# A change to a kernel

A Trainium2 kernel in Tile for eight cores. Each change is traced through the code before it is run; then its result is given, and at the end why.

## The inputs

From the reference program:

~~~python
kernel_name = 'mk_adaln_d1_jaxref_r8_7e6d00'
_drawn_inputs = setup_float32
def setup_float32(seed: int=0):
    np.random.seed(seed)
    _w = jnp.asarray
    def _L0_attn_setup():
        import jax, jax.numpy as jnp
        import numpy as np
        B, S, D = (8, 256, 128)
        EPS = 1e-07
        def _loc_weights(steps):
            idx = jnp.arange(steps)
            location = jnp.abs(idx[None, :] - idx[:, None]).astype(jnp.float32)
            lw = 1.0 / (location + EPS) * (location != 0).astype(jnp.float32)
            return lw
        key = jax.random.key(0)
        kx, kw = jax.random.split(key)
        x = jax.random.normal(kx, (B, S, D), dtype=jnp.float32)
        limit = float(np.sqrt(6.0 / (D + D)))
        W = jax.random.uniform(kw, (D, D), dtype=jnp.float32, minval=-limit, maxval=limit)
        b = jnp.zeros((D,), dtype=jnp.float32)
        return {'x': x, 'W': W, 'b': b}
    _L0_attn_in = _L0_attn_setup()
    def _L0_ffn_setup():
        import jax, jax.numpy as jnp
        import numpy as np
        D_MODEL, D_FF, N_EXPERTS, TOP_K = (128, 512, 8, 2)
        BATCH, SEQ = (2, 256)
        key = jax.random.key(0)
        ks = jax.random.split(key, 10)
        s = 0.02
        return {'x': jax.random.normal(ks[0], (BATCH, SEQ, D_MODEL), jnp.float32), 'Wg': jax.random.normal(ks[1], (D_MODEL, N_EXPERTS), jnp.float32) * s, 'W1': jax.random.normal(ks[2], (N_EXPERTS, D_MODEL, D_FF), jnp.float32) * s, 'b1': jnp.zeros((N_EXPERTS, D_FF), jnp.float32), 'W2': jax.random.normal(ks[3], (N_EXPERTS, D_FF, D_MODEL), jnp.float32) * s, 'b2': jnp.zeros((N_EXPERTS, D_MODEL), jnp.float32), 'Ws1': jax.random.normal(ks[4], (D_MODEL, D_FF), jnp.float32) * s, 'bs1': jnp.zeros((D_FF,), jnp.float32), 'Ws2': jax.random.normal(ks[5], (D_FF, D_MODEL), jnp.float32) * s, 'bs2': jnp.zeros((D_MODEL,), jnp.float32)}
    _L0_ffn_in = _L0_ffn_setup()
    _L0_c = _w((lambda *s: np.random.randn(*s).astype(np.float32) * 0.05)(8, 128))
    _L0_wmod = _w((lambda *s: np.random.randn(*s).astype(np.float32) * 0.05)(128, 6 * 128) * 128 ** (-0.5))
    _d = {'L0_attn_x': _L0_attn_in['x'], 'L0_attn_W': _L0_attn_in['W'], 'L0_attn_b': _L0_attn_in['b'], 'L0_ffn_Wg': _L0_ffn_in['Wg'], 'L0_ffn_W1': _L0_ffn_in['W1'], 'L0_ffn_b1': _L0_ffn_in['b1'], 'L0_ffn_W2': _L0_ffn_in['W2'], 'L0_ffn_b2': _L0_ffn_in['b2'], 'L0_ffn_Ws1': _L0_ffn_in['Ws1'], 'L0_ffn_bs1': _L0_ffn_in['bs1'], 'L0_ffn_Ws2': _L0_ffn_in['Ws2'], 'L0_ffn_bs2': _L0_ffn_in['bs2'], 'L0_c': _L0_c, 'L0_wmod': _L0_wmod}
    _x0 = _d['L0_attn_x']
    _d['L0_attn_x'] = jax.random.normal(jax.random.fold_in(jax.random.key(0), 1), (8, 1024, 128), dtype=_x0.dtype)
    del _x0
    return _d
def setup_float32(seed=0):
    import zlib
    import numpy as np
    out = dict(_drawn_inputs(seed))
    spreads = {'L0_attn_b': (0.0, 0.8),
     'L0_ffn_b1': (0.0, 0.8),
     'L0_ffn_b2': (0.0, 0.462),
     'L0_ffn_bs1': (0.0, 0.8),
     'L0_ffn_bs2': (0.0, 0.336)}
    factors = {'L0_attn_W': 8.0,
     'L0_ffn_Wg': 2.872,
     'L0_ffn_W1': 5.207,
     'L0_ffn_W2': 4.073,
     'L0_ffn_Ws1': 3.706,
     'L0_ffn_Ws2': 2.849}
    for name, (base, spread) in spreads.items():
        noise = np.random.default_rng([zlib.crc32(name.encode()), seed]).standard_normal(out[name].shape)
        drawn = base * np.exp(spread * noise) if base else spread * noise
        out[name] = jnp.asarray(drawn.astype(out[name].dtype))
    for name, factor in factors.items():
        out[name] = (out[name] * factor).astype(out[name].dtype)
    return out
def setup_inputs():
    return {k: jnp.asarray(v).astype(jnp.bfloat16) for k, v in setup_float32(0).items()}
~~~

## The kernel

This version passes the check below.

~~~python
from contextlib import ExitStack
from itertools import chain
import ml_dtypes
import numpy as np
import concourse.bass as bass
from concourse import mybir
from concourse.libnrt import (
    PhysicalAddress,
    get_dma_mask_from_physical,
    logical_to_physical_core_id,
)
F32 = mybir.dt.float32
BF = mybir.dt.bfloat16
I32 = mybir.dt.int32
ALU = mybir.AluOpType
AF = mybir.ActivationFunctionType
ET = mybir.EngineType
EIGHT = ("core_a", "core_b", "hbm")
def input_shard_spec():
    return {"L0_attn_x": (EIGHT, None, None), "L0_c": (EIGHT, None)}
def kernel(tc, ins, outs):
    nc = tc.nc
    out = outs[0]
    x, W, b = ins["L0_attn_x"], ins["L0_attn_W"], ins["L0_attn_b"]
    Wg, W1, b1 = ins["L0_ffn_Wg"], ins["L0_ffn_W1"], ins["L0_ffn_b1"]
    W2, b2 = ins["L0_ffn_W2"], ins["L0_ffn_b2"]
    Ws1, bs1 = ins["L0_ffn_Ws1"], ins["L0_ffn_bs1"]
    Ws2, bs2 = ins["L0_ffn_Ws2"], ins["L0_ffn_bs2"]
    c, wmod = ins["L0_c"], ins["L0_wmod"]
    P = 128
    J = 8
    E = 8
    NQ = 4
    V, G, A, T = nc.vector, nc.gpsimd, nc.scalar, nc.tensor
    with ExitStack() as st:
        cp = st.enter_context(tc.tile_pool(name="const", bufs=1))
        wk = st.enter_context(tc.tile_pool(name="work", bufs=2))
        dp = st.enter_context(tc.tile_pool(name="dram", bufs=2, space=bass.MemoryType.DRAM))
        ps = st.enter_context(tc.tile_pool(name="psum", bufs=2, space=bass.MemoryType.PSUM))
        A.preload_act_table(AF.Tanh)
        K = 2 * J - 1
        dist = np.abs(8 * (np.arange(P)[:, None, None] - np.arange(P)[None, None, :])
                      - (np.arange(K)[None, :, None] - 7)).astype(np.float32)
        table = np.zeros((P, K + 2, P), np.float32)
        table[:, 2:] = (np.float32(1) / (dist + np.float32(1e-7))) * (dist != 0)
        table[:, 0] = np.eye(P)
        table[:, 1] = -np.eye(P)
        cdram = nc.inline_tensor(table.astype(ml_dtypes.bfloat16), name="loc_table")
        cst = cp.tile([P, K + 2, P], BF, name="cst")
        ident, negI = cst[:, 0, :], cst[:, 1, :]
        xt = cp.tile([P, J, P], BF, name="xt")
        xv = x[0].rearrange("(p j) d -> p j d", j=J)
        ccol = cp.tile([P, 1], BF, name="ccol")
        wm = cp.tile([P, 768], BF, name="wm")
        Wsb = cp.tile([P, P], BF, name="Wsb")
        bcol = cp.tile([P, 1], BF, name="bcol")
        nc.sync.dma_start(out=xt[:, 0:4, :], in_=xv[:, 0:4, :])
        nc.scalar.dma_start(out=ccol[:], in_=c.rearrange("o d -> d o"), allow_slow_non_contiguous=True)
        nc.scalar.dma_start(out=wm[:], in_=wmod[:, :])
        nc.sync.dma_start(out=xt[:, 4:8, :], in_=xv[:, 4:8, :])
        nc.sync.dma_start(out=cst[:, 0:11, :], in_=cdram[:, 0:11, :])
        nc.scalar.dma_start(out=Wsb[:], in_=W[:, :])
        nc.scalar.dma_start(out=bcol[:], in_=b.rearrange("(d o) -> d o", o=1), allow_slow_non_contiguous=True)
        nc.sync.dma_start(out=cst[:, 11:, :], in_=cdram[:, 11:, :])
        W1r = cp.tile([P, E + 1, 512], BF, name="W1r")
        W2r = cp.tile([P, E + 1, 4, P], BF, name="W2r")
        Wgr = cp.tile([P, E], BF, name="Wgr")
        b1r = cp.tile([1, E + 1, 512], BF, name="b1r")
        b2r = cp.tile([E + 1, P], BF, name="b2r")
        nc.sync.dma_start(out=Wgr[:], in_=Wg[:, :])
        nc.sync.dma_start(out=W1r[:, 0, :], in_=Ws1[:, :])
        nc.sync.dma_start(out=b1r[:, 0:1, :], in_=bs1.rearrange("(a b f) -> a b f", a=1, b=1))
        nc.sync.dma_start(out=b1r[:, 1:, :], in_=b1.rearrange("(a e) f -> a e f", a=1))
        nc.sync.dma_start(out=W1r[:, 1:5, :], in_=W1[0:4].rearrange("e d f -> d e f"))
        nc.sync.dma_start(out=W1r[:, 5:9, :], in_=W1[4:8].rearrange("e d f -> d e f"))
        nc.sync.dma_start(out=W2r[:, 0, :, :], in_=Ws2.rearrange("(k f) d -> f k d", f=P))
        nc.sync.dma_start(out=b2r[0:E, :], in_=b2[:, :])
        nc.sync.dma_start(out=b2r[E:E + 1, :], in_=bs2.rearrange("(a f) -> a f", a=1))
        for e in range(0, E, 4):
            nc.sync.dma_start(out=W2r[:, 1 + e:5 + e, :, :].rearrange("f e k d -> f (e k) d"),
                              in_=W2[e:e + 4].rearrange("e (k f) d -> f (e k) d", f=P))
        ones = cp.tile([P, P], F32, name="ones")
        zer = cp.tile([P, P], F32, name="zer")
        V.memset(ones[:], 1.0)
        V.memset(zer[:], 0.0)
        mhalf = cp.tile([P, 4], F32, name="mhalf")
        V.memset(mhalf[:], -0.5)
        identf = cp.tile([P, P], F32, name="identf")
        G.affine_select(out=identf[:], in_=ones[:], pattern=[[-1, P]], compare_op=ALU.is_equal,
                        fill=0.0, base=0, channel_multiplier=1)
        sel = cp.tile([E, E, P], BF, name="sel")
        G.tensor_copy(out=sel[:], in_=identf[0:E, 0:E].unsqueeze(2).to_broadcast([E, E, P]))
        M1 = cp.tile([P, P], F32, name="M1")
        G.affine_select(out=M1[:, 0:127], in_=zer[:, 0:127], pattern=[[0, 127]], compare_op=ALU.not_equal,
                        fill=-1.0, base=-127, channel_multiplier=1)
        G.memset(M1[:, 127:128], 0.0)
        G.tensor_tensor(out=M1[:, 0:127], in0=M1[:, 0:127], in1=identf[:, 0:127], op=ALU.add)
        e127 = cp.tile([1, P], BF, name="e127")
        V.memset(e127[:], 0.0)
        V.memset(e127[:, 127:128], 1.0)
        iota8 = cp.tile([P, E], F32, name="iota8")
        G.iota(out=iota8[:], pattern=[[1, E]], base=0, channel_multiplier=0,
               allow_small_or_imprecise_dtypes=True)
        n2s, cms = [], []
        for i in range(2):
            n2 = cp.tile([P, 2, P], F32, name=f"n2_{i}")
            G.memset(n2[:, :, P - 1:P], 1.0)
            n2s.append(n2)
            cm = cp.tile([P, 2, E + 2], BF, name=f"cm_{i}")
            G.memset(cm[:], 1.0)
            cms.append(cm)
        th = cp.tile([P, 1], F32, name="th")
        A.activation(out=th[:], in_=ccol[:], func=AF.Tanh, scale=0.5)
        sg = cp.tile([P, 1], F32, name="sg")
        V.tensor_scalar(out=sg[:], in0=th[:], scalar1=0.5, scalar2=0.5, op0=ALU.mult, op1=ALU.add)
        sl = cp.tile([P, 1], F32, name="sl")
        V.tensor_tensor(out=sl[:], in0=sg[:], in1=ccol[:], op=ALU.mult)
        hiB = cp.tile([P, P], BF, name="hiB")
        loB = cp.tile([P, P], BF, name="loB")
        V.tensor_scalar(out=hiB[:], in0=ones[:], scalar1=sl[:, 0:1], scalar2=None, op0=ALU.mult)
        lo = cp.tile([P, 1], F32, name="lo")
        V.tensor_tensor(out=lo[:], in0=sl[:], in1=hiB[:, 0:1], op=ALU.subtract)
        V.tensor_scalar(out=loB[:], in0=ones[:], scalar1=lo[:, 0:1], scalar2=None, op0=ALU.mult)
        mcp = ps.tile([P, 8], F32, name="mcp", tag="sp")
        cols = [0, 1, 3, 4]
        for n, j in enumerate(cols):
            T.matmul(mcp[:, n:n + 1], lhsT=wm[:, j * P:(j + 1) * P], rhs=hiB[:, 0:1], start=(n == 0), stop=False,
                     skip_group_check=True)
        for n, j in enumerate(cols):
            T.matmul(mcp[:, n:n + 1], lhsT=wm[:, j * P:(j + 1) * P], rhs=loB[:, 0:1], start=False, stop=(n == 3),
                     skip_group_check=True)
        mc = cp.tile([P, 4], F32, name="mc")
        V.tensor_copy(out=mc[:], in_=mcp[:, 0:4])
        V.tensor_scalar(out=mc[:, 1:4:2], in0=mc[:, 1:4:2], scalar1=1.0, scalar2=None, op0=ALU.add)
        sa_c, ca_c, sb_c, cb_c = (mc[:, i:i + 1] for i in range(4))
        def ln_stats(src, n, tag):
            stt = wk.tile([P, n, 6], F32, name="stt", tag=f"stt{tag}")
            mv = wk.tile([P, n, 2], F32, name="mv", tag=f"mv{tag}")
            for i, s in enumerate(src):
                V.bn_stats(out=stt[:, i, :], in_=s)
            for i in range(n):
                V.bn_aggr(out=mv[:, i, :], in_=stt[:, i, :])
            rs = wk.tile([P, n], F32, name="rs", tag=f"rs{tag}")
            V.tensor_scalar(out=rs[:], in0=mv[:, :, 1], scalar1=1e-5, scalar2=None, op0=ALU.add)
            G.tensor_tensor(out=rs[:], in0=rs[:], in1=mhalf[:, 0:n], op=ALU.pow)
            return mv, rs
        n1 = cp.tile([P, J, P], BF, name="n1")
        vt = cp.tile([P, J, P + 1], BF, name="vt")
        V.memset(vt[:, :, P:P + 1], 1.0)
        hT = cp.tile([P, J * P], BF, name="hT")
        xT = cp.tile([P, J * P], BF, name="xT")
        xs = cp.tile([P, J, P], F32, name="xs")
        bc32 = cp.tile([P, 1], F32, name="bc32")
        V.tensor_copy(out=bc32[:], in_=bcol[:])
        for h in range(2):
            js = range(4 * h, 4 * h + 4)
            mv, rs = ln_stats([xt[:, j, :] for j in js], 4, "a")
            for i, j in enumerate(js):
                V.tensor_scalar(out=n1[:, j, :], in0=xt[:, j, :], scalar1=mv[:, i, 0:1], scalar2=rs[:, i:i + 1],
                                op0=ALU.subtract, op1=ALU.mult)
            tp = ps.tile([P, 4, P], BF, name="tp", tag="sp")
            for i, j in enumerate(js):
                T.transpose(tp[:, i, :], n1[:, j, :], ident)
            A.activation(out=hT[:, 512 * h:512 * h + 512], in_=tp[:].rearrange("p a b -> p (a b)"),
                         func=AF.Identity, scale=ca_c, bias=sa_c)
            xp = ps.tile([P, 512], F32, name="xp", tag="sp")
            T.matmul(xp[:], lhsT=Wsb[:], rhs=hT[:, 512 * h:512 * h + 512], start=True, stop=True)
            A.activation(out=xT[:, 512 * h:512 * h + 512], in_=xp[:], func=AF.Identity, bias=bc32[:, 0:1])
        mbp = ps.tile([P, 512], F32, name="mbp", tag="hid")
        for n, w in enumerate((hiB, loB)):
            T.matmul(mbp[:, 0:384], lhsT=w[:], rhs=wm[:, 0:384], start=(n == 0), stop=False, skip_group_check=True)
            T.matmul(mbp[:, 384:512], lhsT=w[:], rhs=wm[:, 640:768], start=False, stop=(n == 1),
                     skip_group_check=True)
        mB = cp.tile([P, 512], F32, name="mB")
        A.copy(out=mB[:], in_=mbp[:])
        g2 = mB[:, 256:512]
        sgn = cp.tile([P, 256], F32, name="sgn")
        mag = cp.tile([P, 256], F32, name="mag")
        V.tensor_scalar(out=sgn[:], in0=g2, scalar1=0.0, scalar2=2.0, op0=ALU.is_ge, op1=ALU.mult)
        A.activation(out=mag[:], in_=mbp[:, 256:512], func=AF.Abs)
        G.tensor_scalar(out=mag[:], in0=mag[:], scalar1=0.25, scalar2=None, op0=ALU.max)
        V.scalar_tensor_tensor(out=g2, in0=sgn[:], scalar=-1.0, in1=mag[:], op0=ALU.add, op1=ALU.mult)
        gaB, gbB = mB[:, 256:384], mB[:, 384:512]
        gvB = cp.tile([P, P], BF, name="gvB")
        V.scalar_tensor_tensor(out=gvB[:], in0=mB[:, 128:256], scalar=1.0, in1=gaB, op0=ALU.add, op1=ALU.mult)
        for h in range(2):
            sl4 = slice(4 * h, 4 * h + 4)
            V.tensor_tensor(out=vt[:, sl4, 0:P], in0=n1[:, sl4, :],
                            in1=gvB[:].unsqueeze(1).to_broadcast([P, 4, P]), op=ALU.mult)
        saB = cp.tile([P, P], F32, name="saB")
        G.tensor_tensor(out=saB[:], in0=mB[:, 0:128], in1=gaB, op=ALU.mult)
        G.tensor_tensor(out=xs[:], in0=xt[:], in1=saB[:].unsqueeze(1).to_broadcast([P, J, P]), op=ALU.add)
        gb16 = cp.tile([P, P], BF, name="gb16")
        G.tensor_copy(out=gb16[:], in_=gbB)
        every = cp.tile([P, NQ, 8, 2 * P], BF, name="every")
        mine = cp.tile([P, J, P], BF, name="mine")
        x2 = cp.tile([P, J, P], F32, name="x2")
        W1p = cp.tile([P, E + 1, 512], BF, name="W1p")
        W2p = cp.tile([P, E + 1, 4, P], BF, name="W2p")
        b2p = cp.tile([E + 1, P], BF, name="b2p")
        Wgf = cp.tile([P, E], F32, name="Wgf")
        def ffn_weights():
            AT32 = cp.tile([P, P], F32, name="AT32")
            AT = cp.tile([P, P], BF, name="AT")
            G.tensor_scalar(out=AT32[:], in0=M1[:], scalar1=cb_c, scalar2=None, op0=ALU.mult)
            G.tensor_copy(out=AT32[:, 127:128], in_=sb_c)
            G.tensor_copy(out=AT[:], in_=AT32[:])
            Wg32 = cp.tile([P, E], F32, name="Wg32")
            V.tensor_copy(out=Wg32[:], in_=Wgr[:])
            gwp = ps.tile([P, E], F32, name="gwp", tag="sp")
            T.matmul(gwp[:], lhsT=AT32[:], rhs=Wg32[:], start=True, stop=True)
            V.tensor_copy(out=Wgf[:], in_=gwp[:])
            for e in range(0, E + 1, 2):
                n = min(2, E + 1 - e)
                wp = ps.tile([P, 2, 512], F32, name="wp", tag="hid")
                for i in range(n):
                    T.matmul(wp[:, i, :], lhsT=AT[:], rhs=W1r[:, e + i, :], start=True, stop=False)
                for i in range(n):
                    T.matmul(wp[:, i, :], lhsT=e127[:], rhs=b1r[:, e + i, :], start=False, stop=True)
                A.copy(out=W1p[:, e:e + n, :], in_=wp[:, 0:n, :])
            G.tensor_tensor(out=b2p[:], in0=b2r[:], in1=gb16[0:E + 1, :], op=ALU.mult)
            for e in range(E + 1):
                G.tensor_tensor(out=W2p[:, e], in0=W2r[:, e], in1=gb16[:].unsqueeze(1).to_broadcast([P, 4, P]),
                                op=ALU.mult)
        def attention(q):
            PT = wk.tile([P, J, 2 * P], BF, name="PT", tag="PT")
            for half in range(2):
                z = wk.tile([P, 4, 2 * P], F32, name="z", tag="z")
                for jp in range(2):
                    j1 = 4 * half + 2 * jp + 1
                    sp = ps.tile([P, 2, 2 * P], F32, name="sp", tag="sp")
                    for i in range(2):
                        jt = j1 - i
                        T.matmul(sp[:, i, :], lhsT=hT[:, jt * P:(jt + 1) * P], rhs=xT[:, 256 * q:256 * q + 256],
                                 start=True, stop=True, skip_group_check=True)
                    k0 = 2 * q - j1 + 7
                    base = cst[:, k0 + 2:k0 + 3, :]
                    lw = bass.AP(base.tensor, base.offset, [base.ap[0], (P, 2), (1, 2 * P)])
                    V.tensor_tensor(out=z[:, 2 * jp:2 * jp + 2, :], in0=sp[:], in1=lw, op=ALU.mult)
                    yield
                A.activation(out=z[:], in_=z[:], func=AF.Tanh)
                A.activation(out=PT[:, 4 * half:4 * half + 4, :], in_=z[:], func=AF.Exp)
                yield
            av = ps.tile([P, 2, P + 1], F32, name="av", tag="av", bufs=1)
            for i in range(2):
                T.matmul(av[:, i, :], lhsT=negI, rhs=vt[:, 2 * q + i, :], start=(i == 0), stop=False,
                         skip_group_check=True)
            for s in range(J):
                jt = s ^ 1
                for i in range(2):
                    T.matmul(av[:, i, :], lhsT=PT[:, s, i * P:(i + 1) * P], rhs=vt[:, jt, :], start=False,
                             stop=(s == J - 1 and i == 1), skip_group_check=True)
            rec = wk.tile([P, 2], F32, name="rec", tag="rec")
            V.tensor_scalar(out=rec[:], in0=av[:, :, P], scalar1=1e-7, scalar2=None, op0=ALU.add)
            V.reciprocal(out=rec[:], in_=rec[:])
            for i in range(2):
                js = 2 * q + i
                V.scalar_tensor_tensor(out=x2[:, js, :], in0=av[:, i, 0:P], scalar=rec[:, i:i + 1],
                                       in1=xs[:, js, :], op0=ALU.mult, op1=ALU.add)
            yield
        hAs, cTs, cBs = {}, {}, {}
        def gate(q):
            js = (2 * q, 2 * q + 1)
            mv, rs = ln_stats([x2[:, j, :] for j in js], 2, "b")
            n2, cm = n2s[q % 2], cms[q % 2]
            for i, j in enumerate(js):
                V.tensor_scalar(out=n2[:, i, 0:P - 1], in0=x2[:, j, 0:P - 1], scalar1=mv[:, i, 0:1],
                                scalar2=rs[:, i:i + 1], op0=ALU.subtract, op1=ALU.mult)
            yield
            tp = ps.tile([P, 2, P], F32, name="tpf", tag="av", bufs=1)
            for i in range(2):
                T.transpose(tp[:, i, :], n2[:, i, :], identf[:])
            nT = wk.tile([P, 2, P], F32, name="nT", tag="nT")
            A.copy(out=nT[:], in_=tp[:])
            hA = wk.tile([P, 2 * P], BF, name="hA", tag="hA", bufs=3)
            V.tensor_copy(out=hA[:], in_=tp[:].rearrange("p a b -> p (a b)"))
            hAs[q] = hA
            yield
            gp = ps.tile([P, 2, E], F32, name="gp", tag="av", bufs=1)
            for i in range(2):
                T.matmul(gp[:, i, :], lhsT=nT[:, i, :], rhs=Wgf[:], start=True, stop=True, skip_group_check=True)
            lg = wk.tile([P, 2, E], F32, name="lg", tag="lg")
            V.tensor_copy(out=lg[:], in_=gp[:])
            mx = wk.tile([P, 2, 8], F32, name="mx", tag="mx")
            ix = wk.tile([P, 2, 8], mybir.dt.uint32, name="ix", tag="ix")
            for i in range(2):
                V.max(out=mx[:, i, :], in_=lg[:, i, :])
            dv = wk.tile([P, 2], F32, name="dv", tag="dv")
            V.tensor_tensor(out=dv[:], in0=mx[:, :, 0], in1=mx[:, :, 1], op=ALU.subtract)
            A.activation(out=dv[:], in_=dv[:], func=AF.Tanh, scale=0.5)
            for i in range(2):
                V.max_index(out=ix[:, i, :], in_max=mx[:, i, :], in_values=lg[:, i, :])
            c1 = wk.tile([P, 2, E], F32, name="c1", tag="c1")
            c2 = wk.tile([P, 2, E], F32, name="c2", tag="c2")
            for k, dst in enumerate((c1, c2)):
                V.tensor_tensor(out=dst[:], in0=iota8[:].unsqueeze(1).to_broadcast([P, 2, E]),
                                in1=ix[:, :, k:k + 1].to_broadcast([P, 2, E]), op=ALU.is_equal)
            w = wk.tile([P, 2, 2], F32, name="w", tag="w")
            for k, sign in enumerate((0.5, -0.5)):
                V.tensor_scalar(out=w[:, :, k], in0=dv[:], scalar1=sign, scalar2=0.5, op0=ALU.mult, op1=ALU.add)
            for k, dst in enumerate((c1, c2)):
                V.tensor_tensor(out=dst[:], in0=dst[:], in1=w[:, :, k:k + 1].to_broadcast([P, 2, E]), op=ALU.mult)
            V.tensor_tensor(out=cm[:, :, 0:E], in0=c1[:], in1=c2[:], op=ALU.add)
            yield
            ctp = ps.tile([E + 1, 2, P], BF, name="ctp", tag="av", bufs=1)
            for i in range(2):
                T.transpose(ctp[:, i, :], cm[:, i, 0:E + 1], ident)
            cT = wk.tile([E + 1, 2, P], BF, name="cT", tag="cT", bufs=3)
            V.tensor_copy(out=cT[:], in_=ctp[:])
            cTs[q] = cT
            cBs[q] = None
            if q > 0:
                cd = dp.tile([E, 2 * P], BF, name="cd", tag="cd")
                cB = wk.tile([P, E, 2 * P], BF, name="cB", tag="cB")
                nc.sync.dma_start(out=cd[:], in_=cT[0:E].rearrange("e a b -> e (a b)"))
                nc.sync.dma_start(out=cB[:].rearrange("p e t -> p (e t)"),
                                  in_=cd[:].rearrange("(o e) t -> o (e t)", o=1).to_broadcast([P, E * 2 * P]))
                cBs[q] = cB
            yield
        ORDER = (0, 3, 1, 2, 6, 4, 5, 7, 8)
        def ffn(q):
            hA, cT, cB = hAs[q], cTs[q], cBs[q]
            y = ps.tile([P, 2, P], F32, name="y", tag="y", bufs=1)
            hcs = {0: hA[:]}
            for n, e in enumerate(ORDER):
                dve = e in (3, 6)
                if cB is not None and dve:
                    hc = hA[:]
                else:
                    if e not in hcs:
                        m = 1 if dve else 2
                        hc2 = wk.tile([P, 2, 2 * P], BF, name="hc2", tag="hc2")
                        if cB is not None:
                            src = cB[:, e - 1:e - 1 + m, :]
                        else:
                            cb = ps.tile([P, 2, 2 * P], F32, name="cb", tag="sp")
                            for i in range(m):
                                T.matmul(cb[:, i, :], lhsT=sel[:, e - 1 + i, :],
                                         rhs=cT[0:E].rearrange("e a b -> e (a b)"), start=True, stop=True,
                                         skip_group_check=True)
                            src = cb[:, 0:m, :]
                        V.tensor_tensor(out=hc2[:, 0:m, :], in0=hA[:].unsqueeze(1).to_broadcast([P, m, 2 * P]),
                                        in1=src, op=ALU.mult)
                        for i in range(m):
                            hcs[e + i] = hc2[:, i, :]
                    hc = hcs[e]
                hp = ps.tile([P, 4, 2 * P], F32, name="hp", tag="hid")
                for f in range(4):
                    T.matmul(hp[:, f, :], lhsT=W1p[:, e, f * P:(f + 1) * P], rhs=hc, start=True, stop=True,
                             skip_group_check=True)
                hd = wk.tile([P, 4, 2 * P], BF, name="hd", tag="hd", bufs=3)
                if not dve:
                    A.activation(out=hd[:], in_=hp[:], func=AF.Relu)
                elif cB is None:
                    V.tensor_scalar(out=hd[:], in0=hp[:], scalar1=0.0, scalar2=None, op0=ALU.max)
                else:
                    V.scalar_tensor_tensor(out=hd[:], in0=hp[:], scalar=0.0,
                                           in1=cB[:, e - 1:e, :].to_broadcast([P, 4, 2 * P]),
                                           op0=ALU.max, op1=ALU.mult)
                if n == 0:
                    for i in range(2):
                        T.matmul(y[:, i, :], lhsT=cT[:, i, :], rhs=b2p[:], start=(i == 0), stop=False,
                                 skip_group_check=True)
                for f in range(4):
                    for i in range(2):
                        T.matmul(y[:, i, :], lhsT=hd[:, f, i * P:(i + 1) * P], rhs=W2p[:, e, f, :], start=False,
                                 stop=(n == E and f == 3 and i == 1), skip_group_check=True)
                yield
            V.tensor_tensor(out=mine[:, 2 * q:2 * q + 2, :], in0=y[:], in1=x2[:, 2 * q:2 * q + 2, :], op=ALU.add)
        ov = out.rearrange("r (p j) d -> p r j d", j=J)
        def phys(node, r):
            return logical_to_physical_core_id(r, node, trn_type="TRN2")
        def send(cc, q):
            for arm in tc.SwitchCoreId([ET.Pool, ET.SP], n=256):
                r = arm.logical % 8
                node = arm.node_id_4
                first = arm.logical - r
                root = phys(node, first)
                if r == 0:
                    inc = sum(bin(get_dma_mask_from_physical(phys(node, first + s), root)).count("1")
                              for s in range(1, 8))
                    nc.sync.dma_start(out=ov[:, 0, 2 * q:2 * q + 2, :], in_=mine[:, 2 * q:2 * q + 2, :])
                    if q == 0:
                        cc.wait_entry_barrier(synchronizes=[every[:]])
                    cc.wait_inc(cc.sems[q], inc, acquire=[every[:, q]])
                    nc.sync.dma_start(out=ov[:, 1:8, 2 * q:2 * q + 2, :].rearrange("p r j d -> p r (j d)"),
                                      in_=every[:, q, 1:8, :])
                else:
                    pa = PhysicalAddress.from_phys(root, node_id=node)
                    cc.remote_dma(every[:, q, r, :], mine[:, 2 * q:2 * q + 2, :].rearrange("p a b -> p (a b)"),
                                  remote_sem=cc.sems[q], pid=pa.pnc, routing_id=pa.rid,
                                  dma_engine_mask=get_dma_mask_from_physical(arm.pa.phys, root))
        with tc.collective(replica_groups=[list(range(8))], shared_outs=[every[:]], sems=NQ) as cc:
            def run(g):
                for _ in g:
                    pass
            def merge(main, back, n_main, n_back):
                done = 0
                for i, _ in enumerate(main):
                    want = -(-(i + 1) * n_back // n_main)
                    while done < want and next(back, True) is None:
                        done += 1
                run(back)
            run(attention(0))
            ffn_weights()
            merge(gate(0), attention(1), 4, 7)
            for q in range(NQ):
                back = []
                if q + 1 < NQ:
                    back.append(gate(q + 1))
                if q + 2 < NQ:
                    back.append(attention(q + 2))
                merge(ffn(q), chain(*back), 9, 11)
                send(cc, q)
~~~

## The check

Each version is built for the chip and then run in the instruction-level simulator with its race detector on. The run must end, and the outputs must be finite and agree with the reference within bounds. A version can fail by a data race, a semaphore race, a deadlock, NaN or inf, wrong values, a read of memory that it has not written, or a refusal by the build. The simulator fills memory that was never written with NaN and refuses most reads of bytes that still belong to an earlier tile. Tile gives a tile its slot at its first write; tiles of one tag take their slots in the order in which the code first writes them, while other ready work may be reordered; a deadlock over slots is found when the kernel is built.

## Change 1, to the kernel above

~~~diff
--- before.py
+++ after.py
@@ -1,5 +1,4 @@
 from contextlib import ExitStack
-from itertools import chain
 import ml_dtypes
 import numpy as np
 import concourse.bass as bass
@@ -121,7 +120,7 @@
         lo = cp.tile([P, 1], F32, name="lo")
         V.tensor_tensor(out=lo[:], in0=sl[:], in1=hiB[:, 0:1], op=ALU.subtract)
         V.tensor_scalar(out=loB[:], in0=ones[:], scalar1=lo[:, 0:1], scalar2=None, op0=ALU.mult)
-        mcp = ps.tile([P, 8], F32, name="mcp", tag="sp")
+        mcp = ps.tile([P, 8], F32, name="mcp", tag="hid", bufs=5)
         cols = [0, 1, 3, 4]
         for n, j in enumerate(cols):
             T.matmul(mcp[:, n:n + 1], lhsT=wm[:, j * P:(j + 1) * P], rhs=hiB[:, 0:1], start=(n == 0), stop=False,
@@ -158,15 +157,15 @@
             for i, j in enumerate(js):
                 V.tensor_scalar(out=n1[:, j, :], in0=xt[:, j, :], scalar1=mv[:, i, 0:1], scalar2=rs[:, i:i + 1],
                                 op0=ALU.subtract, op1=ALU.mult)
-            tp = ps.tile([P, 4, P], BF, name="tp", tag="sp")
+            tp = ps.tile([P, 4, P], BF, name="tp", tag="hid", bufs=5)
             for i, j in enumerate(js):
                 T.transpose(tp[:, i, :], n1[:, j, :], ident)
             A.activation(out=hT[:, 512 * h:512 * h + 512], in_=tp[:].rearrange("p a b -> p (a b)"),
                          func=AF.Identity, scale=ca_c, bias=sa_c)
-            xp = ps.tile([P, 512], F32, name="xp", tag="sp")
+            xp = ps.tile([P, 512], F32, name="xp", tag="hid", bufs=5)
             T.matmul(xp[:], lhsT=Wsb[:], rhs=hT[:, 512 * h:512 * h + 512], start=True, stop=True)
             A.activation(out=xT[:, 512 * h:512 * h + 512], in_=xp[:], func=AF.Identity, bias=bc32[:, 0:1])
-        mbp = ps.tile([P, 512], F32, name="mbp", tag="hid")
+        mbp = ps.tile([P, 512], F32, name="mbp", tag="hid", bufs=5)
         for n, w in enumerate((hiB, loB)):
             T.matmul(mbp[:, 0:384], lhsT=w[:], rhs=wm[:, 0:384], start=(n == 0), stop=False, skip_group_check=True)
             T.matmul(mbp[:, 384:512], lhsT=w[:], rhs=wm[:, 640:768], start=False, stop=(n == 1),
@@ -199,6 +198,7 @@
         W2p = cp.tile([P, E + 1, 4, P], BF, name="W2p")
         b2p = cp.tile([E + 1, P], BF, name="b2p")
         Wgf = cp.tile([P, E], F32, name="Wgf")
+        ORDER = (0, 3, 1, 2, 6, 4, 5, 8, 7)
         def ffn_weights():
             AT32 = cp.tile([P, P], F32, name="AT32")
             AT = cp.tile([P, P], BF, name="AT")
@@ -207,49 +207,53 @@
             G.tensor_copy(out=AT[:], in_=AT32[:])
             Wg32 = cp.tile([P, E], F32, name="Wg32")
             V.tensor_copy(out=Wg32[:], in_=Wgr[:])
-            gwp = ps.tile([P, E], F32, name="gwp", tag="sp")
+            gwp = ps.tile([P, E], F32, name="gwp", tag="hid", bufs=5)
             T.matmul(gwp[:], lhsT=AT32[:], rhs=Wg32[:], start=True, stop=True)
             V.tensor_copy(out=Wgf[:], in_=gwp[:])
-            for e in range(0, E + 1, 2):
-                n = min(2, E + 1 - e)
-                wp = ps.tile([P, 2, 512], F32, name="wp", tag="hid")
-                for i in range(n):
-                    T.matmul(wp[:, i, :], lhsT=AT[:], rhs=W1r[:, e + i, :], start=True, stop=False)
-                for i in range(n):
-                    T.matmul(wp[:, i, :], lhsT=e127[:], rhs=b1r[:, e + i, :], start=False, stop=True)
-                A.copy(out=W1p[:, e:e + n, :], in_=wp[:, 0:n, :])
+            for e in ORDER:
+                wp = ps.tile([P, 512], F32, name="wp", tag="hid", bufs=5)
+                T.matmul(wp[:], lhsT=AT[:], rhs=W1r[:, e, :], start=True, stop=False)
+                T.matmul(wp[:], lhsT=e127[:], rhs=b1r[:, e, :], start=False, stop=True)
+                A.copy(out=W1p[:, e, :], in_=wp[:])
             G.tensor_tensor(out=b2p[:], in0=b2r[:], in1=gb16[0:E + 1, :], op=ALU.mult)
-            for e in range(E + 1):
+            for e in ORDER:
                 G.tensor_tensor(out=W2p[:, e], in0=W2r[:, e], in1=gb16[:].unsqueeze(1).to_broadcast([P, 4, P]),
                                 op=ALU.mult)
-        def attention(q):
-            PT = wk.tile([P, J, 2 * P], BF, name="PT", tag="PT")
-            for half in range(2):
-                z = wk.tile([P, 4, 2 * P], F32, name="z", tag="z")
-                for jp in range(2):
-                    j1 = 4 * half + 2 * jp + 1
-                    sp = ps.tile([P, 2, 2 * P], F32, name="sp", tag="sp")
-                    for i in range(2):
-                        jt = j1 - i
-                        T.matmul(sp[:, i, :], lhsT=hT[:, jt * P:(jt + 1) * P], rhs=xT[:, 256 * q:256 * q + 256],
-                                 start=True, stop=True, skip_group_check=True)
-                    k0 = 2 * q - j1 + 7
-                    base = cst[:, k0 + 2:k0 + 3, :]
-                    lw = bass.AP(base.tensor, base.offset, [base.ap[0], (P, 2), (1, 2 * P)])
-                    V.tensor_tensor(out=z[:, 2 * jp:2 * jp + 2, :], in0=sp[:], in1=lw, op=ALU.mult)
-                    yield
-                A.activation(out=z[:], in_=z[:], func=AF.Tanh)
-                A.activation(out=PT[:, 4 * half:4 * half + 4, :], in_=z[:], func=AF.Exp)
-                yield
-            av = ps.tile([P, 2, P + 1], F32, name="av", tag="av", bufs=1)
-            for i in range(2):
-                T.matmul(av[:, i, :], lhsT=negI, rhs=vt[:, 2 * q + i, :], start=(i == 0), stop=False,
-                         skip_group_check=True)
-            for s in range(J):
+        PTs, avs, hAs, cTs, cBs = {}, {}, {}, {}, {}
+        sps, zs = {}, {}
+        def a_s(q, p, tag="sp", bufs=1):
+            if p == 0:
+                PTs[q] = wk.tile([P, J, 2 * P], BF, name="PT", tag="PT")
+            sp = ps.tile([P, 2, 2 * P], F32, name="sp", tag=tag, bufs=bufs)
+            for i in range(2):
+                jt = 2 * p + 1 - i
+                T.matmul(sp[:, i, :], lhsT=hT[:, jt * P:(jt + 1) * P], rhs=xT[:, 256 * q:256 * q + 256],
+                         start=True, stop=True, skip_group_check=True)
+            sps[q, p] = sp
+        def a_z(q, p):
+            z = wk.tile([P, 2, 2 * P], F32, name="z", tag="z", bufs=3)
+            k0 = 2 * q - 2 * p + 6
+            base = cst[:, k0 + 2:k0 + 3, :]
+            lw = bass.AP(base.tensor, base.offset, [base.ap[0], (P, 2), (1, 2 * P)])
+            V.tensor_tensor(out=z[:], in0=sps[q, p][:], in1=lw, op=ALU.mult)
+            zs[q, p] = z
+        def a_t(q, p):
+            A.activation(out=zs[q, p][:], in_=zs[q, p][:], func=AF.Tanh)
+        def a_e(q, p):
+            A.activation(out=PTs[q][:, 2 * p:2 * p + 2, :], in_=zs[q, p][:], func=AF.Exp)
+        def a_v(q, p):
+            if p == 0:
+                avs[q] = ps.tile([P, 2, P + 1], F32, name="av", tag="av", bufs=1)
+                for i in range(2):
+                    T.matmul(avs[q][:, i, :], lhsT=negI, rhs=vt[:, 2 * q + i, :], start=(i == 0), stop=False,
+                             skip_group_check=True)
+            for s in (2 * p, 2 * p + 1):
                 jt = s ^ 1
                 for i in range(2):
-                    T.matmul(av[:, i, :], lhsT=PT[:, s, i * P:(i + 1) * P], rhs=vt[:, jt, :], start=False,
+                    T.matmul(avs[q][:, i, :], lhsT=PTs[q][:, s, i * P:(i + 1) * P], rhs=vt[:, jt, :], start=False,
                              stop=(s == J - 1 and i == 1), skip_group_check=True)
+        def a_x(q):
+            av = avs[q]
             rec = wk.tile([P, 2], F32, name="rec", tag="rec")
             V.tensor_scalar(out=rec[:], in0=av[:, :, P], scalar1=1e-7, scalar2=None, op0=ALU.add)
             V.reciprocal(out=rec[:], in_=rec[:])
@@ -257,11 +261,10 @@
                 js = 2 * q + i
                 V.scalar_tensor_tensor(out=x2[:, js, :], in0=av[:, i, 0:P], scalar=rec[:, i:i + 1],
                                        in1=xs[:, js, :], op0=ALU.mult, op1=ALU.add)
-            yield
-        hAs, cTs, cBs = {}, {}, {}
         def gate(q):
             js = (2 * q, 2 * q + 1)
             mv, rs = ln_stats([x2[:, j, :] for j in js], 2, "b")
+            yield
             n2, cm = n2s[q % 2], cms[q % 2]
             for i, j in enumerate(js):
                 V.tensor_scalar(out=n2[:, i, 0:P - 1], in0=x2[:, j, 0:P - 1], scalar1=mv[:, i, 0:1],
@@ -270,6 +273,7 @@
             tp = ps.tile([P, 2, P], F32, name="tpf", tag="av", bufs=1)
             for i in range(2):
                 T.transpose(tp[:, i, :], n2[:, i, :], identf[:])
+            yield
             nT = wk.tile([P, 2, P], F32, name="nT", tag="nT")
             A.copy(out=nT[:], in_=tp[:])
             hA = wk.tile([P, 2 * P], BF, name="hA", tag="hA", bufs=3)
@@ -279,6 +283,7 @@
             gp = ps.tile([P, 2, E], F32, name="gp", tag="av", bufs=1)
             for i in range(2):
                 T.matmul(gp[:, i, :], lhsT=nT[:, i, :], rhs=Wgf[:], start=True, stop=True, skip_group_check=True)
+            yield
             lg = wk.tile([P, 2, E], F32, name="lg", tag="lg")
             V.tensor_copy(out=lg[:], in_=gp[:])
             mx = wk.tile([P, 2, 8], F32, name="mx", tag="mx")
@@ -287,14 +292,16 @@
                 V.max(out=mx[:, i, :], in_=lg[:, i, :])
             dv = wk.tile([P, 2], F32, name="dv", tag="dv")
             V.tensor_tensor(out=dv[:], in0=mx[:, :, 0], in1=mx[:, :, 1], op=ALU.subtract)
+            for i in range(2):
+                V.max_index(out=ix[:, i, :], in_max=mx[:, i, :], in_values=lg[:, i, :])
+            yield
             A.activation(out=dv[:], in_=dv[:], func=AF.Tanh, scale=0.5)
-            for i in range(2):
-                V.max_index(out=ix[:, i, :], in_max=mx[:, i, :], in_values=lg[:, i, :])
             c1 = wk.tile([P, 2, E], F32, name="c1", tag="c1")
             c2 = wk.tile([P, 2, E], F32, name="c2", tag="c2")
             for k, dst in enumerate((c1, c2)):
                 V.tensor_tensor(out=dst[:], in0=iota8[:].unsqueeze(1).to_broadcast([P, 2, E]),
                                 in1=ix[:, :, k:k + 1].to_broadcast([P, 2, E]), op=ALU.is_equal)
+            yield
             w = wk.tile([P, 2, 2], F32, name="w", tag="w")
             for k, sign in enumerate((0.5, -0.5)):
                 V.tensor_scalar(out=w[:, :, k], in0=dv[:], scalar1=sign, scalar2=0.5, op0=ALU.mult, op1=ALU.add)
@@ -305,6 +312,7 @@
             ctp = ps.tile([E + 1, 2, P], BF, name="ctp", tag="av", bufs=1)
             for i in range(2):
                 T.transpose(ctp[:, i, :], cm[:, i, 0:E + 1], ident)
+            yield
             cT = wk.tile([E + 1, 2, P], BF, name="cT", tag="cT", bufs=3)
             V.tensor_copy(out=cT[:], in_=ctp[:])
             cTs[q] = cT
@@ -317,56 +325,61 @@
                                   in_=cd[:].rearrange("(o e) t -> o (e t)", o=1).to_broadcast([P, E * 2 * P]))
                 cBs[q] = cB
             yield
-        ORDER = (0, 3, 1, 2, 6, 4, 5, 7, 8)
-        def ffn(q):
-            hA, cT, cB = hAs[q], cTs[q], cBs[q]
-            y = ps.tile([P, 2, P], F32, name="y", tag="y", bufs=1)
-            hcs = {0: hA[:]}
-            for n, e in enumerate(ORDER):
-                dve = e in (3, 6)
-                if cB is not None and dve:
-                    hc = hA[:]
-                else:
-                    if e not in hcs:
-                        m = 1 if dve else 2
-                        hc2 = wk.tile([P, 2, 2 * P], BF, name="hc2", tag="hc2")
-                        if cB is not None:
-                            src = cB[:, e - 1:e - 1 + m, :]
-                        else:
-                            cb = ps.tile([P, 2, 2 * P], F32, name="cb", tag="sp")
-                            for i in range(m):
-                                T.matmul(cb[:, i, :], lhsT=sel[:, e - 1 + i, :],
-                                         rhs=cT[0:E].rearrange("e a b -> e (a b)"), start=True, stop=True,
-                                         skip_group_check=True)
-                            src = cb[:, 0:m, :]
-                        V.tensor_tensor(out=hc2[:, 0:m, :], in0=hA[:].unsqueeze(1).to_broadcast([P, m, 2 * P]),
-                                        in1=src, op=ALU.mult)
-                        for i in range(m):
-                            hcs[e + i] = hc2[:, i, :]
-                    hc = hcs[e]
-                hp = ps.tile([P, 4, 2 * P], F32, name="hp", tag="hid")
-                for f in range(4):
-                    T.matmul(hp[:, f, :], lhsT=W1p[:, e, f * P:(f + 1) * P], rhs=hc, start=True, stop=True,
+        AE, DE = (0, 1, 2, 4, 5, 7), (3, 6, 8)
+        UNITS = []
+        for k in range(6):
+            UNITS += [(AE[k], 0), (AE[k], 1), (DE[k // 2], k % 2)]
+        NU = len(UNITS)
+        LAG = 4
+        hcs, hds, ys = {}, {}, {}
+        def make_hc(q, e0, m):
+            hc2 = wk.tile([P, 2, 2 * P], BF, name="hc2", tag="hc2", bufs=4)
+            if cBs[q] is not None:
+                src = cBs[q][:, e0 - 1:e0 - 1 + m, :]
+            else:
+                cb = ps.tile([P, 2, 2 * P], F32, name="cb", tag="sp", bufs=1)
+                for i in range(m):
+                    T.matmul(cb[:, i, :], lhsT=sel[:, e0 - 1 + i, :], rhs=cTs[q][0:E].rearrange("e a b -> e (a b)"),
+                             start=True, stop=True, skip_group_check=True)
+                src = cb[:, 0:m, :]
+            V.tensor_tensor(out=hc2[:, 0:m, :], in0=hAs[q][:].unsqueeze(1).to_broadcast([P, m, 2 * P]),
+                            in1=src, op=ALU.mult)
+            for i in range(m):
+                hcs[q, e0 + i] = hc2[:, i, :]
+        def mm1(q, u):
+            e, h = UNITS[u]
+            dve = e in DE
+            late = dve and cBs[q] is not None
+            hc = hAs[q][:] if e == 0 or late else hcs[q, e]
+            hp = ps.tile([P, 2, 2 * P], F32, name="hp", tag="hid", bufs=5)
+            for i in range(2):
+                f = 2 * h + i
+                T.matmul(hp[:, i, :], lhsT=W1p[:, e, f * P:(f + 1) * P], rhs=hc, start=True, stop=True,
+                         skip_group_check=True)
+            hd = wk.tile([P, 2, 2 * P], BF, name="hd", tag="hd", bufs=6)
+            if not dve:
+                A.activation(out=hd[:], in_=hp[:], func=AF.Relu)
+            elif not late:
+                V.tensor_scalar(out=hd[:], in0=hp[:], scalar1=0.0, scalar2=None, op0=ALU.max)
+            else:
+                V.scalar_tensor_tensor(out=hd[:], in0=hp[:], scalar=0.0,
+                                       in1=cBs[q][:, e - 1:e, :].to_broadcast([P, 2, 2 * P]),
+                                       op0=ALU.max, op1=ALU.mult)
+            hds[q, u] = hd
+        def mm2(q, u):
+            e, h = UNITS[u]
+            if u == 0:
+                ys[q] = ps.tile([P, 2, P], F32, name="y", tag="y", bufs=1)
+            y, hd = ys[q], hds[q, u]
+            for f in range(2):
+                for i in range(2):
+                    T.matmul(y[:, i, :], lhsT=hd[:, f, i * P:(i + 1) * P], rhs=W2p[:, e, 2 * h + f, :],
+                             start=(u == 0 and f == 0 and i == 0), stop=False, skip_group_check=True)
+            if u == NU - 1:
+                for i in range(2):
+                    T.matmul(y[:, i, :], lhsT=cTs[q][:, i, :], rhs=b2p[:], start=False, stop=(i == 1),
                              skip_group_check=True)
-                hd = wk.tile([P, 4, 2 * P], BF, name="hd", tag="hd", bufs=3)
-                if not dve:
-                    A.activation(out=hd[:], in_=hp[:], func=AF.Relu)
-                elif cB is None:
-                    V.tensor_scalar(out=hd[:], in0=hp[:], scalar1=0.0, scalar2=None, op0=ALU.max)
-                else:
-                    V.scalar_tensor_tensor(out=hd[:], in0=hp[:], scalar=0.0,
-                                           in1=cB[:, e - 1:e, :].to_broadcast([P, 4, 2 * P]),
-                                           op0=ALU.max, op1=ALU.mult)
-                if n == 0:
-                    for i in range(2):
-                        T.matmul(y[:, i, :], lhsT=cT[:, i, :], rhs=b2p[:], start=(i == 0), stop=False,
-                                 skip_group_check=True)
-                for f in range(4):
-                    for i in range(2):
-                        T.matmul(y[:, i, :], lhsT=hd[:, f, i * P:(i + 1) * P], rhs=W2p[:, e, f, :], start=False,
-                                 stop=(n == E and f == 3 and i == 1), skip_group_check=True)
-                yield
-            V.tensor_tensor(out=mine[:, 2 * q:2 * q + 2, :], in0=y[:], in1=x2[:, 2 * q:2 * q + 2, :], op=ALU.add)
+                V.tensor_tensor(out=mine[:, 2 * q:2 * q + 2, :], in0=y[:], in1=x2[:, 2 * q:2 * q + 2, :], op=ALU.add)
         ov = out.rearrange("r (p j) d -> p r j d", j=J)
         def phys(node, r):
             return logical_to_physical_core_id(r, node, trn_type="TRN2")
@@ -391,24 +404,52 @@
                                   remote_sem=cc.sems[q], pid=pa.pnc, routing_id=pa.rid,
                                   dma_engine_mask=get_dma_mask_from_physical(arm.pa.phys, root))
         with tc.collective(replica_groups=[list(range(8))], shared_outs=[every[:]], sems=NQ) as cc:
-            def run(g):
-                for _ in g:
-                    pass
-            def merge(main, back, n_main, n_back):
-                done = 0
-                for i, _ in enumerate(main):
-                    want = -(-(i + 1) * n_back // n_main)
-                    while done < want and next(back, True) is None:
-                        done += 1
-                run(back)
-            run(attention(0))
+            plan = {0: ["g", "s0"], 1: ["z0"], 2: ["g", "t0"], 3: ["g", "e0", "s1"], 4: ["g", "z1"], 5: ["g", "t1"],
+                    6: ["g", "e1"], 7: ["g", "s2"], 8: ["z2"], 9: ["g", "t2"], 10: ["g", "e2", "s3"], 11: ["g", "z3"],
+                    12: ["t3", "v0"], 13: ["e3", "v1"], 14: ["v2"], 16: ["v3"], 17: ["x"]}
+            for p in range(4):
+                a_s(0, p, "hid", 5)
+                a_z(0, p)
+                a_t(0, p)
+                a_e(0, p)
+                a_v(0, p)
+            a_x(0)
             ffn_weights()
-            merge(gate(0), attention(1), 4, 7)
-            for q in range(NQ):
-                back = []
-                if q + 1 < NQ:
-                    back.append(gate(q + 1))
-                if q + 2 < NQ:
-                    back.append(attention(q + 2))
-                merge(ffn(q), chain(*back), 9, 11)
-                send(cc, q)
+            g0 = gate(0)
+            for _ in g0:
+                pass
+            for p in range(4):
+                a_s(1, p)
+                a_z(1, p)
+                a_t(1, p)
+                a_e(1, p)
+            for p in range(4):
+                a_v(1, p)
+            a_x(1)
+            pieces = {"s": a_s, "z": a_z, "t": a_t, "e": a_e, "v": a_v}
+            with tc.manual_schedule(engines={ET.PE, ET.Activation, ET.DVE}):
+                for g in range(NQ * NU + LAG):
+                    q, u = divmod(g, NU)
+                    if u == 0 and q + 1 < NQ:
+                        bg = gate(q + 1)
+                    if q < NQ:
+                        if q == 0:
+                            for e0 in {0: (1, 3), 5: (5,), 11: (7,)}.get(u, ()):
+                                make_hc(0, e0, 2)
+                        else:
+                            for e0, m in {2: ((1, 2),), 7: ((4, 2),), 13: ((7, 1),)}.get(u, ()):
+                                make_hc(q, e0, m)
+                        mm1(q, u)
+                    for w in plan.get(u, ()):
+                        if w == "g":
+                            if q + 1 < NQ:
+                                next(bg)
+                        elif q + 2 < NQ:
+                            if w == "x":
+                                a_x(q + 2)
+                            else:
+                                pieces[w[0]](q + 2, int(w[1]))
+                    if g >= LAG:
+                        mm2(*divmod(g - LAG, NU))
+                        if (g - LAG) % NU == NU - 1:
+                            send(cc, (g - LAG) // NU)
~~~

### Trace

1. The hunks in order:
 - The `chain` import goes.
 - `mcp`, `tp`, `xp` and `gwp` move to PSUM tag `hid`, where `mbp` and `wp` already are, all with `bufs=5`. `wp` becomes `[P, 512]`, one expert per tile, in `ORDER`.
 - `attention` splits into `a_s`, `a_z`, `a_t`, `a_e`, `a_v` and `a_x`. `sp` now has `bufs=1`, and `z` is `[P, 2, 256]` with 3 buffers.
 - `gate` gets more yields.
 - `ffn` becomes `make_hc` (`cb` on tag `sp`, `bufs=1`; `hc2` with 4), `mm1` (`hp` on `hid`; `hd` with 6) and `mm2` (`y`, lag 4). The bias matmul moves to the end.
 - The driver becomes a `plan` table inside `tc.manual_schedule(engines={ET.PE, ET.Activation, ET.DVE})`.

2. PSUM space. A `hid` tile is at most 512 fp32, which is 2 KiB or one bank, times 5. `sp` is 2 x 256 x 4 = 2 KiB, one bank. `av` is 2 x 129 x 4 = 1032 B, one bank, and `y` takes one. That makes 8, exactly the eight banks stated by the Trainium skill's page "PSUM — Partial Sum Buffer". SBUF: `hd` stays 6 KiB, `z` falls from 8 to 6, and `hc2` grows from 2 to 4. No growth.

3. Prologue. Is `W1p` complete? `ORDER` = (0, 3, 1, 2, 6, 4, 5, 8, 7) names all nine experts, so `W1p` and `W2p` are fully written. Each `wp` has one start and one stop in its own bank. `a_s(0, p, "hid", 5)` makes four tiles, each read by `a_z(0, p)` directly after. In `a_v`, p = 0 starts the bank with `start=(i == 0)`; the second half finds its bits clear and overwrites. The table index `k0 = 2 * q - 2 * p + 6` equals the old `2 * q - j1 + 7` with j1 = 2p+1. At q = 3, p = 0 the view reaches column 16 of 17. These hold.

4. Gate count. The yields follow stats, `n2`, transposes, `hA`, `gp`, `max_index`, `c1`/`c2`, `cm`, `ctp` and `cT`: 10. The plan has "g" at u = 0, 2, 3, 4, 5, 6, 7, 9, 10, 11: 10 calls, so `next(bg)` never exhausts. `cT` is copied at u = 11, and `v0`, the next user of `av`, comes at u = 12. `x` reads `av` at u = 17, ahead of the next `tpf` at u = 3. The single `av` slot is handed over in a workable order.

5. Units. They include u0 (0,0), u1 (0,1), u2 (3,0), u3 (1,0), u5 (3,1), u6 (2,0), u8 (6,0), u9 (4,0), u11 (6,1), u12 (5,0), u14 (8,0), u15 (7,0), u17 (8,1). For q = 0, `make_hc` gives experts 1-4 at u0, 5-6 at u5 and 7-8 at u11, all ahead of their reads. For q >= 1 it gives 1-2 at u2, 4-5 at u7 and 7 at u13; 3, 6 and 8 take `hAs[q]` and multiply by `cB` late. No missing key.

6. `hd`: `mm1` at step g precedes `mm2` of g-4, so five are live out of six. `y`: `mine` for q is written at u = 3 of the next quarter, and the next `y` is first written at u = 4. Bias last: `start=False` adds onto bits set by unit 0, and `stop` comes on the last. The first `mm2` alone has start, and the second column half finds clear bits. Closed by `start=(u == 0 and f == 0 and i == 0)`.

7. Tag `sp`, one slot. Inside the manual block it carries both `sp(q+2, p)` and, for q = 0, `cb`. Is each tile's last reader ahead of the next tile's first write? In q = 0:
 - u0: `cb`(1), read by its multiply; `cb`(3), read by its multiply; then `s0`.
 - u1: `z0` reads it.
 - u3: `s1`; u4: `z1`.
 - u5: `cb`(5) and its multiply, before `mm1`.
 - u7: `s2`; u8: `z2`.
 - u10: `"s3"` writes `sp(2, 3)`.
 - u11: `{0: (1, 3), 5: (5,), 11: (7,)}` calls `make_hc(0, 7, 2)` ahead of the plan entry `11: ["g", "z3"]`.

8. At u11 the slot is held by `sp(2, 3)`, whose only reader is `a_z(2, 3)`: `in0=sps[q, p][:]` on VectorE. That read is written after `make_hc(0, 7, 2)`. TensorE's `cb` matmul needs the slot, hence needs `z3`. The `hc2` multiply on VectorE needs the `cb` matmul through `src = cb[:, 0:m, :]`. VectorE's code order is `hc2` multiply, then gate work, then `z3`.

9. Could `z3` go ahead of the multiply? Ordinary Tile scheduling could reorder ready work. Here the code is under `manual_schedule` with `ET.DVE` and `ET.PE` named, which by its name keeps the written order on those engines; its implementation is left out. With that order, `z3` waits behind the multiply, the multiply waits for the `cb` matmul, and the matmul waits for `z3`. The cycle is closed. `s3` does run, since q + 2 = 2 < 4.

10. Could `cb` get another slot? `bufs=1` is passed both in `a_s` by default and in `make_hc`, so no. For q >= 1 `cBs[q]` is not None and no `cb` is made, so the cycle occurs only in q = 0.

11. Remaining: `send(0)` falls at g = 21 and the `cd` DMA for gate 2 at u = 11 of q = 1, so the sync queue keeps its former relative order. `cB` with two buffers: `cB(3)` comes at u11 of q = 2, after `ffn(1)`'s last use. No other fault is seen.

12. Weighing: the only fault is the one-slot cycle among `s3`, the `cb` of experts 7 and 8, and `z3`. With VectorE held to code order it arises on every schedule and would show while slots are assigned at the build. The remaining doubt is whether the manual block really fixes that order. Forecast: a deadlock over the `sp` slot.

Verdict before the run: it deadlocks (chance of passing: 8 in 100).

### Result

The version deadlocked.

~~~text
concourse.bass_interp.DeadlockException: Deadlock detected!
Tile cb_662 (needed by I-663, InstMatmult from kernel.py::342) is waiting for a slot of tag 'sp' of pool 'psum' (bufs=1); all of that tag's slots are held by sp_654.
If the tiles on a line above must be live at the same time, raise bufs= for their tag or give some of them another tag.
Core 0, ins I-664, InstMatmult from kernel.py::342 deadlocked waiting for instruction I-663, InstMatmult from kernel.py::342 to start in instruction I-664
Core 0, ins I-665, InstTensorTensor from kernel.py::345 deadlocked waiting for instruction I-663, InstMatmult from kernel.py::342 to complete in instruction I-665
Core 0, ins I-665, InstTensorTensor from kernel.py::345 deadlocked waiting for instruction I-664, InstMatmult from kernel.py::342 to complete in instruction I-665
Core 0, ins I-667, InstMatmult from kernel.py::357 deadlocked waiting for instruction I-664, InstMatmult from kernel.py::342 to start in instruction I-667
Core 0, ins I-668, InstMatmult from kernel.py::357 deadlocked waiting for instruction I-667, InstMatmult from kernel.py::357 to start in instruction I-668
Core 0, ins I-670, InstTensorScalarPtr from kernel.py::363 deadlocked waiting for instruction I-667, InstMatmult from kernel.py::357 to complete in instruction I-670
Core 0, ins I-670, InstTensorScalarPtr from kernel.py::363 deadlocked waiting for instruction I-668, InstMatmult from kernel.py::357 to complete in instruction I-670
Core 0, ins I-670, InstTensorScalarPtr from kernel.py::363 deadlocked waiting for instruction I-665, InstTensorTensor from kernel.py::345 to start in instruction I-670
Core 0, ins I-672, InstTensorCopy from kernel.py::317 deadlocked waiting for instruction I-670, InstTensorScalarPtr from kernel.py::363 to start in instruction I-672
Core 0, ins I-675, InstDMACopy from kernel.py::323 deadlocked waiting for instruction I-672, 
~~~

## Trying a fix

Steps 7 to 9 found this fault. `sp_654` is `sp(2, 3)`; `cb_662` is the tile of `make_hc(0, 7, 2)`; I-663 and I-664 are its matmuls, and I-665 is the multiply ahead of `z3`. The printed message is cut at I-675. `z3` must precede that `cb`.

~~~diff
--- before.py
+++ after.py
@@ -435,5 +435,5 @@
                     if q < NQ:
                         if q == 0:
-                            for e0 in {0: (1, 3), 5: (5,), 11: (7,)}.get(u, ()):
+                            for e0 in {0: (1, 3), 5: (5,), 12: (7,)}.get(u, ()):
                                 make_hc(0, e0, 2)
                         else:
~~~

At u = 12 `z3` is already written, so the `sp` slot can pass to `cb`. Experts 8 and 7 are first read at u = 14 and u = 15, so their `hc2` is in time. The other `cb` tiles, at u = 0 and u = 5, fall between a finished `z` and the next `s`. Slot counts stay the same, with PSUM at eight banks. The main risk is a hidden fault in the `send` arms inside the manual block or in a later quarter. Chance of passing: 86 in 100.

The patched version passed the check.

The run confirms that moving the `cb` of experts 7 and 8 past `z3` lets the build and the eight-core simulation finish; the patched version was not run on a chip. The patch cures the fault. It gives up one unit of lead, since experts 8 and 7 are still first read at u = 14 and u = 15. Writing `s3` at u = 11, directly before `z3`, would be another place to mend, so `z3` need not precede that `cb`: it is enough that the `cb` does not fall between `s3` and `z3`.

## Why change 1 failed

The rule is that a one-slot tag passes on only after the holder's last read, so that read may not stand, on an engine kept in written order, behind work that needs the next tile. Here the fault comes from `bufs=1`, from a `plan` that lets a `cb` fall between `s3` and `z3`, and from `tc.manual_schedule` naming `ET.DVE`. Before the change tag `sp` had two slots, and each `sp` tile was read by its multiply before the next `yield`, so no `cb` was written between a tile and its reader.

On a chip. The build stops while the instructions are being ordered, so no program exists and nothing reaches a chip.

The trace in hindsight. Steps 7 and 8 decide the case and hold. Step 9 rested on a guess from the name `manual_schedule`; the message bears it out, with VectorE instructions waiting for earlier ones of the same engine to start. Step 8's VectorE list leaves out the `V.tensor_scalar` of unit 11, which changes nothing. No second fault was named, and the patched version showed none.

To carry over. When two kinds of tile share a one-slot tag inside a fixed written order, list each tile's first write and last read by step, and check that no new tile's write, and no instruction that depends on it, stands ahead of the holder's last read on the same engine, or ahead, on its own engine, of an instruction that this read waits for.
